# A change to a kernel

A Trainium2 kernel in raw Bass. Each change is traced through the code before it is run; then its result is given, and at the end why.

## The inputs

The reference program's inputs, by name, type and shape:

~~~text
x: float32 [8, 256, 128]
ctx_1024: float32 [8, 256, 128]
mask_Bx1xSxS2_ik1: int32 [8, 1, 256, 256]
L0_attn_w_qkv: float32 [384, 128]
L0_attn_w_out: float32 [128, 128]
L0_attn_fc_code: float32 [1, 16, 2, 8]
L0_xattn_igate_kernel: float32 [384, 4]
L0_xattn_igate_bias: float32 [4]
L0_xattn_fgate_kernel: float32 [384, 4]
L0_xattn_fgate_bias: float32 [4]
L0_xattn_rms_scale: float32 [32]
L0_ffn_W_fc: float32 [512, 128]
L0_ffn_ln_w: float32 [512]
L0_ffn_ln_b: float32 [512]
L0_ffn_W_proj: float32 [128, 512]
L1_attn_norm_w: float32 [128]
L1_attn_norm_b: float32 [128]
L1_attn_in_w: float32 [256, 128]
L1_attn_in_b: float32 [256]
L1_attn_conv_w: float32 [128, 1, 3]
L1_attn_conv_b: float32 [128]
L1_attn_dt_w: float32 [64, 128]
L1_attn_dt_b: float32 [64]
L1_attn_b_w: float32 [64, 128]
L1_attn_b_b: float32 [64]
L1_attn_c_w: float32 [64, 128]
L1_attn_c_b: float32 [64]
L1_attn_a_log: float32 [64]
L1_attn_d: float32 [128]
L1_attn_out_w: float32 [128, 192]
L1_attn_out_b: float32 [128]
L1_xattn_Wk: float32 [128, 128]
L1_xattn_bk: float32 [128]
L1_xattn_Wq: float32 [128, 128]
L1_xattn_bq: float32 [128]
L1_xattn_Wv: float32 [128, 128]
L1_xattn_bv: float32 [128]
L1_xattn_W1: float32 [128, 512]
L1_xattn_b1: float32 [512]
L1_xattn_W2: float32 [512, 128]
L1_xattn_b2: float32 [128]
L1_ffn_W_in: float32 [21840, 128]
L1_ffn_b_in: float32 [21840]
L1_ffn_W_out: float32 [128, 21840]
L2_attn_Wq: float32 [128, 128]
L2_attn_Wk: float32 [128, 128]
L2_attn_Wv: float32 [128, 128]
L2_attn_Wo: float32 [128, 128]
L2_xattn_Wv: float32 [8, 8]
L2_xattn_Wk: float32 [8, 8]
L2_xattn_Wq: float32 [8, 8]
L2_xattn_Wo: float32 [128, 128]
L2_xattn_bo: float32 [128]
L2_ffn_router_w: float32 [128, 8]
L2_ffn_router_b: float32 [8]
L2_ffn_sw1: float32 [128, 256]
L2_ffn_sb1: float32 [256]
L2_ffn_sw2: float32 [256, 128]
L2_ffn_sb2: float32 [128]
L2_ffn_rw1: float32 [8, 128, 256]
L2_ffn_rb1: float32 [8, 256]
L2_ffn_rw2: float32 [8, 256, 128]
L2_ffn_rb2: float32 [8, 128]
L3_attn_W_dq: float32 [32, 128]
L3_attn_W_uq: float32 [128, 32]
L3_attn_W_dkv: float32 [32, 128]
L3_attn_W_uk: float32 [128, 32]
L3_attn_W_uv: float32 [128, 32]
L3_attn_W_o: float32 [128, 128]
L3_xattn_Wq1: float32 [128, 128]
L3_xattn_Wk1: float32 [128, 128]
L3_xattn_Wv1: float32 [128, 128]
L3_xattn_Wq2: float32 [128, 128]
L3_xattn_Wk2: float32 [128, 128]
L3_xattn_Wv2: float32 [128, 128]
L3_xattn_fc1_w: float32 [128, 128]
L3_xattn_fc1_b: float32 [128]
L3_xattn_fc2_w: float32 [128, 128]
L3_xattn_fc2_b: float32 [128]
L3_xattn_ln1_g: float32 [128]
L3_xattn_ln1_b: float32 [128]
L3_xattn_ln2_g: float32 [128]
L3_xattn_ln2_b: float32 [128]
L3_xattn_ln3_g: float32 [128]
L3_xattn_ln3_b: float32 [128]
L3_ffn_w_ln1: float32 [128]
L3_ffn_Wq: float32 [128, 1024]
L3_ffn_Wkva: float32 [128, 48]
L3_ffn_Wkvb: float32 [16, 512]
L3_ffn_Wo: float32 [1024, 128]
L3_ffn_w_ln2: float32 [128]
L3_ffn_Wgate: float32 [128, 8]
L3_ffn_expert_bias: float32 [8]
L3_ffn_Wg: float32 [8, 128, 64]
L3_ffn_Wu: float32 [8, 128, 64]
L3_ffn_Wd: float32 [8, 64, 128]
L3_ffn_sWg: float32 [1, 128, 64]
L3_ffn_sWu: float32 [1, 128, 64]
L3_ffn_sWd: float32 [1, 64, 128]
~~~

## The kernel

This version passes the check below. Parts that the changes do not touch are left out, as marked.

~~~python
from contextlib import ExitStack
import numpy as np
import concourse.bass as bass
from concourse import mybir
F32 = mybir.dt.float32
BF16 = mybir.dt.bfloat16
I32 = mybir.dt.int32
U32 = mybir.dt.uint32
ALU = mybir.AluOpType
ACT = mybir.ActivationFunctionType
AX = mybir.AxisListType
P = 128
B = 8
T = 256
D = 128
NT = B * T // P
TILES = 4
COLS = TILES * P
TURNS = NT // TILES
# ... lines 20 to 22 left out
class Chain:
    def __init__(self, eng, sem, turn=0, per_turn=0):
        self.eng, self.sem, self.base, self.per_turn, self.n = eng, sem, turn * per_turn, per_turn, 0
    def __call__(self, step):
        self.n += 1
        step.then_inc(self.sem, 1)
        self.eng.wait_ge(self.sem, self.base + self.n)
    def end(self):
        assert self.n == self.per_turn, f"{self.sem} counts {self.n} steps in a turn"
def tiles_of(x, turn, j=None):
# ... lines 33 to 39 left out
        sem = lambda n: g.semaphore(nc, ctx, name + "_" + n)
# ... lines 41 to 60 left out
def normalise(v, g, t, dst):
    for j in range(TILES):
        n = bass.ds(t * TILES + j, 1)
        last = v.tensor_scalar(dst[:, j, :], tiles_of(g.x, t, j), g.moments[:, n, 0:1].rearrange("p n o -> p (n o)"),
                               g.rstd[:, n], ALU.subtract, ALU.mult)
    return last
def take_stats(v, g, t):
    for j in range(TILES):
        last = v.bn_stats(g.x_stats[:, bass.ds(t * TILES + j, 1), :].rearrange("p n s -> p (n s)"), tiles_of(g.x, t, j))
    return last
def layer0_attention(nc, g, w):
    HEAD, CODES = 8, 2
    SCALE = HEAD ** -0.5
    with ExitStack() as ctx:
        sb = lambda n, s, d=F32: ctx.enter_context(nc.sbuf_tensor("a0_" + n, s, d))
        ps = lambda n, s, d=F32: ctx.enter_context(nc.psum_tensor("a0_" + n, s, d))
        sem = lambda n: g.semaphore(nc, ctx, "a0_" + n)
        code_mix = sb("code_mix", [P, CODES, P])
        w_code = sb("w_code", [P, 2 * CODES, P])
        xn = sb("xn", [P, TILES, D])
        xnT = sb("xnT", [P, COLS])
# ... lines 82 to 92 left out
        ps_t = ps("ps_t", [P, COLS])
        ps_q = ps("ps_q", [P, CODES, COLS])
        ps_k = ps("ps_k", [P, CODES, COLS])
        ps_v = ps("ps_v", [P, COLS])
        ps_o = ps("ps_o", [P, TILES, D])
        steps, mixed, w_made, w_ready = sem("steps"), sem("mixed"), sem("w_made"), sem("w_ready")
        xn_ready, xT_made, xnT_ready = sem("xn_ready"), sem("xT_made"), sem("xnT_ready")
        qkv_made, q0_ready, max_ready = sem("qkv_made"), sem("q0_ready"), sem("max_ready")
        key_ready, qsub_ready, qexp_ready = sem("key_ready"), sem("qsub_ready"), sem("qexp_ready")
        mix_ready, out_made, added = sem("mix_ready"), sem("out_made"), sem("added")
# ... lines 103 to 106 left out
        def _(v):
# ... lines 108 to 122 left out
            def turn(t):
# ... lines 124 to 160 left out
        def _(pe):
# ... lines 162 to 167 left out
            def turn_tokens(t):
                pe.wait_ge(xn_ready, t + 1)
                for j in range(TILES):
                    last = pe.transpose(ps_t[:, j * P:(j + 1) * P], xn[:, j, :], g.ident)
                last.then_inc(xT_made, 1)
            def project(t):
                pe.wait_ge(xnT_ready, t + 1)
                pe.wait_ge(key_ready, t)
                for c in range(CODES):
                    last = pe.matmul(ps_k[:, c, :], w_code[:, CODES + c, :], xnT[:, :], start=True, stop=True)
                last.then_inc(k_made, 1)
                pe.wait_ge(qsub_ready, t)
                for c in range(CODES):
                    pe.matmul(ps_q[:, c, :], w_code[:, c, :], xnT[:, :], start=True, stop=True)
                pe.wait_ge(kv_ready, t)
                pe.matmul(ps_v[:, :], w["wvT"], xnT[:, :], start=True, stop=True).then_inc(qkv_made, 1)
# ... lines 184 to 197 left out
        def _(a):
            a.wait_ge(w_made, 1)
            a.activation(w_code[:, :, :], ps_o[:, :, :], ACT.Copy).then_inc(w_ready, 1)
            def copy_tokens(t):
                a.wait_ge(xT_made, t + 1)
                a.activation(xnT[:, :], ps_t[:, :], ACT.Copy).then_inc(xnT_ready, 1)
            def turn(t, is_last):
# ... lines 205 to 220 left out
def layer0_mlstm(nc, g, w):
    NH, HD = 4, 32
    V1 = HD + 1
    WIDE = T + P
    ALL = NT * P
    UNITS = B
# ... lines 227 to 230 left out
    with ExitStack() as ctx:
        sb = lambda n, s, d=F32: ctx.enter_context(nc.sbuf_tensor("x0_" + n, s, d))
        ps = lambda n, s, d=F32: ctx.enter_context(nc.psum_tensor("x0_" + n, s, d))
        sem = lambda n: g.semaphore(nc, ctx, "x0_" + n)
        v_ones = sb("v_ones", [P, NT, NH, V1])
        xn, xnT = sb("xn", [P, 2, TILES, D]), sb("xnT", [P, ALL])
# ... lines 237 to 250 left out
        ps_t = ps("ps_t", [P, COLS])
# ... lines 252 to 258 left out
        steps, v_ready = sem("steps"), sem("v_ready")
        xn_ready, xT_made, xnT_ready, gates_made = sem("xn_ready"), sem("xT_made"), sem("xnT_ready"), sem("gates_made")
# ... lines 261 to 283 left out
        def _(v):
# ... lines 285 to 288 left out
            def normalise_turn(t):
                if t >= 2:
                    v.wait_ge(xT_made, t - 1)
                for j in range(TILES):
                    n = t * TILES + j
                    last = v.tensor_scalar(xn[:, t % 2, j, :], g.x[:, n, :], g.moments[:, n, 0:1], g.rstd[:, n:n + 1],
                                           ALU.subtract, ALU.mult)
                last.then_inc(xn_ready, 1)
# ... lines 297 to 332 left out
            def weigh(n):
                v.wait_ge(decay_ready, n + 1)
                if n >= 2:
                    v.wait_ge(out_made, n - 1)
                for pair in range(NH // 2):
                    v.wait_ge(kq_made, 2 * n + pair + 1)
                    hh = slice(2 * pair, 2 * pair + 2)
                    v.scalar_tensor_tensor(weight[:, n % 2, hh, :], ps_kq[:, hh, 0:WIDE], HD ** -0.5, decay[:, n % 2, hh, :],
                                           ALU.mult, ALU.mult).then_inc(weighted, 1)
# ... lines 342 to 391 left out
        def _(pe):
            pe.wait_ge(g.loaded["L0_xattn"], 16)
            pe.wait_ge(g.loaded["context"], 32)
            def turn_tokens(t):
                pe.wait_ge(xn_ready, t + 1)
                if t >= 2:
                    pe.wait_ge(xnT_ready, t - 1)
                for j in range(TILES):
                    last = pe.transpose(ps_turn[t % 2][:, j * P:(j + 1) * P], xn[:, t % 2, j, :], g.ident)
                last.then_inc(xT_made, 1)
# ... lines 402 to 505 left out
def layer0_ternary_ffn(nc, g, w):
# ... lines 507 to 509 left out
    with ExitStack() as ctx:
        sb = lambda n, s, d=F32: ctx.enter_context(nc.sbuf_tensor("f0_" + n, s, d))
        ps = lambda n, s, d=F32: ctx.enter_context(nc.psum_tensor("f0_" + n, s, d))
        sem = lambda n: g.semaphore(nc, ctx, "f0_" + n)
        total, gamma = sb("total", [P, 2]), sb("gamma", [P, 2])
        ternary, negative = sb("ternary", [P, 2, HID]), sb("negative", [P, 2, HID])
        xn, xnT = sb("xn", [P, 2, TILES, D]), sb("xnT", [P, 2, COLS])
# ... lines 517 to 520 left out
        ps_t = ps("ps_t", [P, COLS])
# ... lines 522 to 524 left out
        xn_ready, xT_made, xnT_ready, h_made, gelu_ready = (
            sem(n) for n in ("xn_ready", "xT_made", "xnT_ready", "h_made", "gelu_ready"))
        stats_ready, root_ready, rstd_ready = sem("stats_ready"), sem("root_ready"), sem("rstd_ready")
        hn_ready, hT_made, hT_ready, out_made, added = (
            sem(n) for n in ("hn_ready", "hT_made", "hT_ready", "out_made", "added"))
        steps = sem("steps")
        block = ctx.enter_context(nc.Block())
        @block.vector
        def _(v):
# ... lines 534 to 539 left out
            def normalise_turn(t):
                if t >= 2:
                    v.wait_ge(xT_made, t - 1)
                normalise(v, g, t, xn[:, t % 2, :, :]).then_inc(xn_ready, 1)
            def copy_tokens(t):
                v.wait_ge(xT_made, t + 1)
                if t >= 2:
                    v.wait_ge(h_made, 2 * (t - 1))
                v.tensor_copy(xnT[:, t % 2, :], ps_t[:, :]).then_inc(xnT_ready, 1)
# ... lines 549 to 584 left out
            def add(t):
                v.wait_ge(out_made, t + 1)
                v.tensor_tensor(tiles_of(g.x, t), tiles_of(g.x, t), ps_o[:, :, :], ALU.add).then_inc(added, 1)
                v.wait_ge(added, t + 1)
                take_stats(v, g, t).then_inc(steps, 1)
# ... lines 590 to 596 left out
        def _(pe):
# ... lines 598 to 600 left out
            def turn_tokens(t):
                pe.wait_ge(xn_ready, t + 1)
                pe.wait_ge(xnT_ready, t)
                for j in range(TILES):
                    last = pe.transpose(ps_t[:, j * P:(j + 1) * P], xn[:, t % 2, j, :], g.ident)
                last.then_inc(xT_made, 1)
            def project(t, half):
                pe.wait_ge(xnT_ready, t + 1)
                if t >= 1:
                    pe.wait_ge(gelu_ready, 2 * (t - 1) + half + 1)
                for j in range(half * PAIR, (half + 1) * PAIR):
                    last = pe.matmul(ps_h[:, j, :], xnT[:, t % 2, j * P:(j + 1) * P], ternary[:, 0, :], start=True, stop=True)
                last.then_inc(h_made, 1)
# ... lines 614 to 662 left out
def layer1_state_space(nc, g, w):
    S = 64
    PAD = T + 2
    BIAS_K, BIAS_AT = 96, 32
    with ExitStack() as ctx:
        sb = lambda n, s, d=F32: ctx.enter_context(nc.sbuf_tensor("a1_" + n, s, d))
        ps = lambda n, s, d=F32: ctx.enter_context(nc.psum_tensor("a1_" + n, s, d))
        sem = lambda n: g.semaphore(nc, ctx, "a1_" + n)
# ... lines 671 to 673 left out
        xn, xnT = sb("xn", [P, TILES, D]), sb("xnT", [P, COLS])
# ... lines 675 to 680 left out
        ps_t, ps_x, ps_z, ps_dtc, ps_b = (ps(n, [P, COLS]) for n in ("ps_t", "ps_x", "ps_z", "ps_dtc", "ps_b"))
        ps_o = ps("ps_o", [P, TILES, D])
        prep, steps, rate_exp, act_steps = sem("prep"), sem("steps"), sem("rate_exp"), sem("act_steps")
        moments_ready, root_ready, x_ready, w_ready = sem("moments_ready"), sem("root_ready"), sem("x_ready"), sem("w_ready")
        xn_ready, xT_made, xnT_ready, xz_made, proj_ready, zT_ready, gates_made = (
            sem(n) for n in ("xn_ready", "xT_made", "xnT_ready", "xz_made", "proj_ready", "zT_ready", "gates_made"))
        soft_ready, dt_ready, decay_ready, tanh_ready, conv_ready, conv_tanh, y_ready, out_made, added, pads = (
# ... lines 688 to 735 left out
            def add(t):
                v.wait_ge(out_made, t + 1)
                v.tensor_tensor(tiles_of(g.x, t), tiles_of(g.x, t), ps_o[:, :, :], ALU.add).then_inc(added, 1)
                v.wait_ge(added, t + 1)
                step(take_stats(v, g, t))
# ... lines 741 to 771 left out
        def _(pe):
            pe.wait_ge(g.loaded["L1_attn"], 16)
            pe.wait_ge(w_ready, 2)
            def turn_tokens(t):
                pe.wait_ge(xn_ready, t + 1)
                for j in range(TILES):
                    last = pe.transpose(ps_t[:, j * P:(j + 1) * P], xn[:, j, :], g.ident)
                last.then_inc(xT_made, 1)
# ... lines 780 to 815 left out
        def _(a):
# ... lines 817 to 832 left out
            def turn(t, is_last):
# ... lines 834 to 854 left out
def attention16(nc, g, w, name, tag, scale, from_x, causal, values_from_x=False, tail=None):
    NH, HD = 16, 8
# ... lines 857 to 862 left out
    WIDE = T + P if causal else 2 * T
    PAIRS = NH // 2
    UNITS = B
    ALL = UNITS * PAIRS
    SIDE = 4
# ... lines 868 to 871 left out
    RINGS, HELD, KEPT = 4, 4, 4
    STACK_DMAS = 2 * len(PRODUCTS) + 1
    with ExitStack() as ctx:
        sb = lambda n, s, d=F32: ctx.enter_context(nc.sbuf_tensor(tag + n, s, d))
        ps = lambda n, s, d=F32: ctx.enter_context(nc.psum_tensor(tag + n, s, d))
        sem = lambda n: g.semaphore(nc, ctx, tag + n)
        xn, xnT = sb("xn", [P, HALVES, D]), sb("xnT", [P, T])
# ... lines 879 to 886 left out
        inverse, mixed = sb("inverse", [P, HALVES, SIDE]), sb("mixed", [P, 2, HALVES, NH, HD])
# ... lines 888 to 900 left out
        xn_ready, xT_made, q_made, k_made, v_made, split = (
            sem(n) for n in ("xn_ready", "xT_made", "q_made", "k_made", "v_made", "split"))
# ... lines 903 to 905 left out
        scored, max_ready, maxima_made, max_split = (sem(n) for n in ("scored", "max_ready", "maxima_made", "max_split"))
        shifted, exped, weighed, sums_ready = sem("shifted"), sem("exped"), sem("weighed"), sem("sums_ready")
        back_made, inverted, mixT_made, y_made, divided, added, stats_taken = (
            sem(n) for n in ("back_made", "inverted", "mixT_made", "y_made", "divided", "added", "stats_taken"))
        steps, pool_steps = sem("steps"), sem("pool_steps")
# ... lines 911 to 1007 left out
        def _(v):
# ... lines 1009 to 1016 left out
            def take_maxima(r):
# ... lines 1018 to 1041 left out
            def divide(n):
# ... lines 1043 to 1045 left out
                v.reciprocal(inverse[:, :, :], of[:, :, :, HD]).then_inc(inverted, 1)
                v.wait_ge(inverted, n + 1)
# ... lines 1048 to 1052 left out
            def add(u):
                of = slice(u * HALVES, (u + 1) * HALVES)
                if tail:
                    v.wait_ge(y_made, u + 1)
# ... lines 1057 to 1061 left out
                last.then_inc(y_taken if tail else added, 1)
                v.wait_ge(y_taken if tail else added, u + 1)
# ... lines 1064 to 1102 left out
        def _(pe):
# ... lines 1104 to 1116 left out
            def turn_tokens(u):
                out = take_side_bank("tokens", u)
                pe.wait_ge(xn_ready, u + 1)
                for half in range(HALVES):
                    last = pe.transpose(out[:, half * P:(half + 1) * P], xn[:, half, :], g.ident)
                last.then_inc(xT_made, 1)
            def project_queries(u):
                out = take_side_bank("q", u)
                pe.wait_ge(tokens_taken, u + 1)
                pe.matmul(out[:, 0:T], w["q"], xnT[:, :], start=True, stop=True).then_inc(q_made, 1)
            def project_keys(u):
                out = take_side_bank("k", u)
                pe.matmul(out[:, 0:T], w["k"], xnT[:, :] if from_x else context_of(u), start=True, stop=True).then_inc(k_made, 1)
            def project_values(u):
                out = take_side_bank("v", u)
                src = xnT[:, :] if values_from_x else context_of(u)
                for half in range(HALVES):
                    at = slice(half * P, (half + 1) * P)
                    last = pe.matmul(out[:, at], src[:, at], w["v"], start=True, stop="v_bias" not in w)
                    if "v_bias" in w:
                        last = pe.matmul(out[:, at], g.ones[0:1, 0:P], w["v_bias"], start=False, stop=True)
                last.then_inc(v_made, 1)
            def stack_of(of, u, p, i, at, n):
                return of[STACK * i:STACK * (i + 1), u % RINGS, p, at:at + n]
            def score(r):
                u, p = divmod(r, PAIRS)
                if p == 0:
                    pe.wait_ge(stacked[u % 2], (u // 2 + 1) * STACK_DMAS * 16)
                    if u < RINGS:
                        pe.wait_ge(constant_rows[u], 48)
                if r >= 2:
                    pe.wait_ge(max_ready, r - 1)
                for half, out in enumerate((slice(0, P), slice(P, WIDE)) if causal else (slice(0, T), slice(T, WIDE))):
                    for i in range(2):
                        pe.matmul(ps_s[:, r % 2, i, out], stack_of(queries, u, p, i, half * P, P),
                                  stack_of(keys, u, p, i, 0, out.stop - out.start), start=half == 0, stop=False)
            def shift(r):
# ... lines 1154 to 1156 left out
                if r >= 1:
                    pe.wait_ge(exped, r)
                for half, out in enumerate((slice(0, T), slice(T, WIDE))):
# ... lines 1160 to 1163 left out
            def hide(banks, u, kind):
                if causal:
                    for part in range(2):
                        for i in range(2):
                            rows = slice(STACK * i, STACK * (i + 1))
                            last = pe.matmul(by_parts(banks[:, i, 0:WIDE]), eyes[rows, part, :],
# ... lines 1170 to 1175 left out
            def weigh(n):
                u, group = divmod(n, GROUPS)
                out = take_sum_bank("weigh", n)
                pe.wait_ge(exped, 2 * n + 2)
# ... lines 1180 to 1205 left out
            def project_out(u):
# ... lines 1207 to 1212 left out
                last.then_inc(y_made, 1)
            for slot in slots:
# ... lines 1215 to 1217 left out
                if pair_at(slot) is not None:
                    score(slot)
# ... lines 1220 to 1223 left out
                if pair_at(slot) is not None:
                    hide(ps_s[:, slot % 2, :, :], slot // PAIRS, 0).then_inc(scored, 1)
# ... lines 1226 to 1233 left out
                if tokens_in(slot) is not None:
                    turn_tokens(tokens_in(slot))
# ... lines 1236 to 1239 left out
                if v_in(slot) is not None:
                    project_values(v_in(slot))
                if weighed_in(r) is not None:
                    weigh(weighed_in(r))
# ... lines 1244 to 1268 left out
        def _(a):
            a.wait_ge(g.loaded[name], 16)
            def take_tokens(u):
                a.wait_ge(xT_made, u + 1)
                if u >= 1:
                    a.wait_ge(v_made, u)
                a.activation(xnT[:, :], ps_p[:, 0:T], ACT.Copy).then_inc(tokens_taken, 1)
# ... lines 1276 to 1281 left out
            def take_values(u):
                a.wait_ge(v_made, u + 1)
                if u == 0:
                    a.wait_ge(ones_ready, 1)
                if u >= KEPT:
                    a.wait_ge(weighed, (u - KEPT + 1) * GROUPS)
                a.activation(v_ones[:, u % KEPT, :, :, 0:HD].rearrange("p j h d -> p (j h) d"),
                             ps_p[:, 0:T].rearrange("p (n d) -> p n d", d=HD), ACT.Copy).then_inc(v_taken, 1)
            def take_probs(r):
# ... lines 1291 to 1293 left out
                a.activation(probs[:, r % HELD, :, :], ps_z[:, :, 0:WIDE], ACT.Exp, scale=scale).then_inc(exped, 1)
            def take_sums(n):
# ... lines 1296 to 1298 left out
                a.activation(sumsT[:, n % 2, :], ps_o[:, 0:T], ACT.Copy).then_inc(sums_ready, 1)
            def take_mixed(u):
                a.wait_ge(mixT_made, u + 1)
                a.activation(mixT[:, u, :], ps_p[:, 0:T], ACT.Copy).then_inc(mix_taken, 1)
# ... lines 1303 to 1306 left out
            for slot in slots:
# ... lines 1308 to 1320 left out
                if v_in(slot) is not None:
                    take_values(v_in(slot))
# ... lines 1323 to 1336 left out
def layer3_latent_attention(nc, g, w):
    with ExitStack() as ctx:
        sb = lambda n, s, d=F32: ctx.enter_context(nc.sbuf_tensor("a3_" + n, s, d))
        sem = lambda n: g.semaphore(nc, ctx, "a3_" + n)
        wide, narrow, values = sb("wide", [P, P]), sb("narrow", [32, P]), sb("v_eff", [32, P])
# ... lines 1342 to 1344 left out
        with ExitStack() as psums, nc.Block() as block:
            ps_w = psums.enter_context(nc.psum_tensor("a3_ps_w", [P, 4, 512], F32))
            @block.tensor
            def _(pe):
# ... lines 1349 to 1355 left out
                pe.matmul(ps_w[:, 0, 0:P], w["dkv"], narrow[:, :], start=True, stop=True)
                pe.matmul(ps_w[:, 1, 0:P], w["dkv"], values[:, :], start=True, stop=True).then_inc(third_made, 1)
            @block.vector
            def _(v):
                v.wait_ge(first_made, 1)
                v.tensor_copy(w_q[:, :], ps_w[:, 0, 0:P])
                v.tensor_copy(wide[:, :], ps_w[:, 1, 0:P])
                v.tensor_copy(values[:, :], ps_w[0:32, 2, 0:P]).then_inc(first_ready, 1)
                v.wait_ge(second_made, 1)
                v.tensor_copy(narrow[:, :], ps_w[0:32, 3, 0:P]).then_inc(second_ready, 1)
                v.wait_ge(third_made, 1)
                v.tensor_copy(w_k[:, :], ps_w[:, 0, 0:P])
                v.tensor_copy(w_v[:, :], ps_w[:, 1, 0:P]).then_inc(third_ready, 1)
                v.wait_ge(third_ready, 1)
        weights = dict(w, q=w_q[:, :], k=w_k[:, :], v=w_v[:, :])
        attention16(nc, g, weights, "L3_attn", "a3_", 8 ** -0.5, from_x=True, causal=("mask", "mask", "maskT", "maskT"),
                    values_from_x=True)
def layer2_attention(nc, g, w):
    SCALE = D ** -0.5
    WIDE = T + P
    with ExitStack() as ctx:
        sb = lambda n, s, d=F32: ctx.enter_context(nc.sbuf_tensor("a2_" + n, s, d))
# ... lines 1378 to 1385 stand in the diff
        ps_s, ps_pT = ps("ps_s", [P, TILES, T]), ps("ps_pT", [P, SEQS, 512])
        (w_made, w_ready, xn_ready, xT_made, xnT_ready, qkv_made, qk_ready, v_ready, scored, max_ready, exped,
# ... lines 1388 to 1393 stand in the diff
            v.wait_ge(g.loaded["L2_attn"], 16)
            v.tensor_copy(ident16[:, :], g.ident)
# ... lines 1396 to 1427 stand in the diff
            pe.matmul(ps_t[:, 0:D], w["wvT"], w["wo"], start=True, stop=True).then_inc(w_made, 1)
# ... lines 1429 to 1448 stand in the diff
                        n = (half + 1) * P
# ... lines 1450 to 1494 stand in the diff
    for j in range(TILES):
        last = v.max(top[:, j, :], probs[:, j, 0:E])
    step(last)
    step(v.memset(top[:, :, 2:8], -1.0))
    v.memset(scratch[:, :], 0.0)
    for j in range(TILES):
        last = v.match_replace(rest[:, j, :], top[:, j, :], probs[:, j, :], -2.0)
    step(last)
    step(v.tensor_tensor(chosen[:, :, :], rest[:, :, 0:E], probs[:, :, 0:E], ALU.not_equal))
    step(v.tensor_tensor(chosen[:, :, :], chosen[:, :, :], probs[:, :, 0:E], ALU.mult))
TOP_TWO_STEPS = 5
def layer2_experts(nc, g, w):
    E, CH = 8, 2
    ITEMS = E + 1
    CHUNKS = ITEMS * CH
    with ExitStack() as ctx:
        sb = lambda n, s, d=F32: ctx.enter_context(nc.sbuf_tensor("f2_" + n, s, d))
        ps = lambda n, s, d=F32: ctx.enter_context(nc.psum_tensor("f2_" + n, s, d))
        sem = lambda n: g.semaphore(nc, ctx, "f2_" + n)
        xn, xnT = sb("xn", [P, TILES, D]), sb("xnT", [P, COLS])
        peak, total, scratch = sb("peak", [P, TILES]), sb("total", [P, TILES]), sb("scratch", [P, 1])
        top, chosen = sb("top", [P, TILES, 8]), sb("chosen", [P, TILES, E])
        probs, rest = sb("probs", [P, TILES, E + 6]), sb("rest", [P, TILES, E + 6])
        chosenT = sb("chosenT", [E, COLS])
        hT = sb("hT", [P, 4, COLS])
        ps_t, ps_r = ps("ps_t", [P, COLS]), ps("ps_r", [P, TILES, E])
        ps_h, ps_y = ps("ps_h", [P, 2, COLS]), ps("ps_y", [P, 2, TILES, D])
        (xn_ready, xT_made, xnT_ready, routed, shifted, exped, chosen_ready, chosenT_made, chosenT_ready,
         up_made, gelu_ready, down_made, added, steps, padded) = (
            sem(n) for n in ("xn_ready", "xT_made", "xnT_ready", "routed", "shifted", "exped", "chosen_ready",
                             "chosenT_made", "chosenT_ready", "up_made", "gelu_ready", "down_made", "added", "steps", "padded"))
# ... lines 1526 to 1528 left out
        def _(v):
            v.memset(probs[:, :, E:E + 6], -1.0).then_inc(padded, 1)
            v.wait_ge(padded, 1)
            def turn(t, is_last):
                step = Chain(v, steps, t, TOP_TWO_STEPS + 5)
# ... lines 1534 to 1536 left out
                v.wait_ge(exped, t + 1)
                step(v.tensor_reduce(total[:, :], probs[:, :, 0:E], AX.X, ALU.add))
                step(v.reciprocal(total[:, :], total[:, :]))
# ... lines 1540 to 1542 left out
                if not is_last:
                    v.wait_ge(xT_made, t + 1)
                    normalise(v, g, t + 1, xn).then_inc(xn_ready, 1)
                for e in range(ITEMS):
                    v.wait_ge(down_made, t * ITEMS + e + 1)
                    if e > 0:
                        v.wait_ge(added, t * ITEMS + e)
# ... lines 1550 to 1555 left out
                    last.then_inc(added, 1)
                v.wait_ge(added, (t + 1) * ITEMS)
                step(take_stats(v, g, t))
                step.end()
            normalise(v, g, 0, xn).then_inc(xn_ready, 1)
            with v.Fori(0, TURNS - 1) as t:
                turn(t, False)
            turn(TURNS - 1, True)
        @block.tensor
        def _(pe):
            pe.wait_ge(g.loaded["L2_ffn"], 16)
            def up(t, i):
                pe.wait_ge(gelu_ready, t * CHUNKS + max(i - 1, 0))
                pe.matmul(ps_h[:, i % 2, :], w["up"][:, i * P:(i + 1) * P], xnT[:, :], start=True, stop=True).then_inc(up_made, 1)
            def down(t, e):
                pe.wait_ge(gelu_ready, t * CHUNKS + CH * (e + 1))
                pe.wait_ge(added, t * ITEMS + max(e - 1, 0))
# ... lines 1573 to 1584 left out
            def turn_tokens(t):
                pe.wait_ge(xn_ready, t + 1)
                pe.wait_ge(chosenT_ready, t)
                for j in range(TILES):
                    last = pe.transpose(ps_t[:, j * P:(j + 1) * P], xn[:, j, :], g.ident)
                last.then_inc(xT_made, 1)
            def turn(t, is_last):
                pe.wait_ge(xnT_ready, t + 1)
                pe.wait_ge(shifted, t)
                for j in range(TILES):
                    pe.matmul(ps_r[:, j, :], xnT[:, j * P:(j + 1) * P], w["router"], start=True, stop=False)
                    last = pe.matmul(ps_r[:, j, :], g.ones[0:1, 0:P], w["router_b"], start=False, stop=True)
                last.then_inc(routed, 1)
                for e in range(ITEMS + 1):
# ... lines 1599 to 1601 left out
                    if e == 5:
                        pe.wait_ge(chosen_ready, t + 1)
                        for j in range(TILES):
                            last = pe.matmul(ps_t[0:E, j * P:(j + 1) * P], chosen[:, j, :], g.ident, start=True, stop=True)
                        last.then_inc(chosenT_made, 1)
                    if e == E and not is_last:
                        turn_tokens(t + 1)
                    if e > 0:
                        down(t, e - 1)
            turn_tokens(0)
            with pe.Fori(0, TURNS - 1) as t:
                turn(t, False)
            turn(TURNS - 1, True)
        @block.scalar
        def _(a):
            a.wait_ge(g.loaded["L2_ffn"], 16)
            def copy_tokens(t):
                a.wait_ge(xT_made, t + 1)
                a.wait_ge(up_made, t * CHUNKS)
                a.activation(xnT[:, :], ps_t[:, :], ACT.Copy).then_inc(xnT_ready, 1)
            def turn(t, is_last):
                for i in range(CHUNKS):
# ... lines 1624 to 1626 left out
                    if i == 1:
                        a.wait_ge(shifted, t + 1)
                        a.activation(probs[:, :, 0:E], probs[:, :, 0:E], ACT.Exp).then_inc(exped, 1)
                    if i == 12:
                        a.wait_ge(chosenT_made, t + 1)
                        a.activation(chosenT[:, :], ps_t[0:E, :], ACT.Copy).then_inc(chosenT_ready, 1)
                if not is_last:
                    copy_tokens(t + 1)
            copy_tokens(0)
            with a.Fori(0, TURNS - 1) as t:
                turn(t, False)
            turn(TURNS - 1, True)
def layer3_block(nc, g, w):
# ... lines 1640 to 1642 left out
    UNITS = B
    ITEMS = [(kind, u) for kind in (SELF, CROSS, MLP) for u in range(UNITS)]
    AGES = 4
    KEPT = 4
    SLOTS = range(len(ITEMS) + AGES - 1)
    with ExitStack() as ctx:
        sb = lambda n, s, d=F32: ctx.enter_context(nc.sbuf_tensor("x3_" + n, s, d))
        ps = lambda n, s, d=F32: ctx.enter_context(nc.psum_tensor("x3_" + n, s, d))
        sem = lambda n: g.semaphore(nc, ctx, "x3_" + n)
        tokens, tokensT = sb("tokens", [P, UNITS * HALVES, D]), sb("tokensT", [P, 2, T])
        qk, values = sb("qk", [P, 2, 2, T]), sb("values", [P, KEPT, HALVES, D])
# ... lines 1654 to 1656 left out
        scores, probsT = sb("scores", [P, 2, HALVES, T]), sb("probsT", [P, 2, 512])
        minus_max, sums, inverse = (sb(n, [P, UNITS * HALVES]) for n in ("minus_max", "sums", "inverse"))
# ... lines 1659 to 1661 left out
        ps_t, ps_a, ps_v, ps_p, ps_z, ps_c = (ps(n, [P, 512]) for n in ("ps_t", "ps_a", "ps_v", "ps_p", "ps_z", "ps_c"))
        ps_s = ps("ps_s", [P, 2, HALVES, T])
        ready = [sem(f"ready{kind}") for kind in (SELF, CROSS, MLP)]
        (tT_made, tT_ready, qkv_made, qk_ready, v_ready, scored, counted, count_made, counts_ready, mask_ready,
         max_ready, exped, pT_made, pT_ready, z_made, attended, var_ready, rstd_ready, h_made, h_ready, y_made, y_added,
         x_added, stats_taken, steps, pool_steps, const_ready) = (
            sem(n) for n in ("tT_made", "tT_ready", "qkv_made", "qk_ready", "v_ready", "scored", "counted", "count_made",
                             "counts_ready", "mask_ready", "max_ready", "exped", "pT_made", "pT_ready", "z_made", "attended",
                             "var_ready", "rstd_ready", "h_made", "h_ready", "y_made", "y_added", "x_added", "stats_taken",
                             "steps", "pool_steps", "const_ready"))
# ... lines 1672 to 1688 left out
        def _(pool):
# ... lines 1690 to 1692 left out
            step = Chain(pool, pool_steps)
            def invert(n):
                u = ITEMS[n][1]
                pool.wait_ge(var_ready, measured.index(n) + 1)
                step(pool.tensor_tensor(rstd[:, tiles(u)], moments[:, tiles(u), 1], g.eps.broadcast_to([P, HALVES]), ALU.add))
                pool.tensor_tensor(rstd[:, tiles(u)], rstd[:, tiles(u)], exponent[:, :], ALU.pow).then_inc(rstd_ready, 1)
# ... lines 1699 to 1706 left out
            for slot in SLOTS:
                if attends_at(slot - 1) is not None and ITEMS[slot - 1][0] == SELF:
                    make_mask(slot - 1)
                if mlp_at(slot - 1) is not None:
                    invert(slot - 1)
                if attends_at(slot - 2) is not None:
                    invert(slot - 2)
        @block.vector
        def _(v):
            step = Chain(v, steps)
# ... lines 1717 to 1722 left out
            def count_keys(n):
                i = att_no[n]
                v.wait_ge(scored, i + 1)
# ... lines 1726 to 1733 left out
            def mask_scores(n):
# ... lines 1735 to 1741 left out
                if i >= 2:
                    v.wait_ge(pT_made, i - 1)
# ... lines 1744 to 1753 left out
            def add_attended(n):
                i, u = att_no[n], ITEMS[n][1]
                v.wait_ge(exped, i + 1)
# ... lines 1757 to 1765 left out
            def add_mlp(n):
                i, u = mlp_no[n], ITEMS[n][1]
                v.wait_ge(y_made, i + 1)
# ... lines 1769 to 1818 left out
        def _(pe):
# ... lines 1820 to 1828 left out
            def wait_for_first_bank(n):
                if attends_at(n - 1) is not None:
                    pe.wait_ge(qk_ready, att_no[n - 1] + 1)
                elif mlp_at(n - 1) is not None:
                    pe.wait_ge(h_ready, mlp_no[n - 1] + 1)
            def project(n):
# ... lines 1835 to 1837 left out
                if att_no[n] >= 1:
                    pe.wait_ge(v_ready, att_no[n])
# ... lines 1840 to 1845 left out
                last.then_inc(qkv_made, 1)
            def score(n):
                i = att_no[n]
                pe.wait_ge(qk_ready, i + 1)
                if i >= 2:
                    pe.wait_ge(max_ready, i - 1)
                for half in range(HALVES):
                    last = pe.matmul(ps_s[:, i % 2, half, :], qk[:, i % 2, 0, half * P:(half + 1) * P], qk[:, i % 2, 1, :],
                                     start=True, stop=True)
                last.then_inc(scored, 1)
# ... lines 1856 to 1861 left out
            def turn_probs(n):
                i, kind = att_no[n], ITEMS[n][0]
                pe.wait_ge(exped, i + 1)
                if i >= 1:
                    pe.wait_ge(pT_ready, i)
                for half in range(HALVES):
                    for q in range(half if kind == SELF else 0, HALVES):
                        last = pe.transpose(ps_p[:, half * T + q * P:half * T + (q + 1) * P],
                                            scores[:, i % 2, q, half * P:(half + 1) * P], g.ident)
                last.then_inc(pT_made, 1)
# ... lines 1872 to 1879 left out
            def weigh(n):
                i, kind = att_no[n], ITEMS[n][0]
                pe.wait_ge(pT_ready, i + 1)
                pe.wait_ge(v_ready, i + 1)
                wait_for_sums_bank(n)
                for q in range(HALVES):
                    halves = range(q + 1) if kind == SELF else range(HALVES)
                    for half in halves:
                        last = pe.matmul(ps_z[:, q * D:(q + 1) * D], probsT[:, i % 2, half * T + q * P:half * T + (q + 1) * P],
                                         values[:, i % KEPT, half, :], start=half == 0, stop=half == halves[-1])
                last.then_inc(z_made, 1)
# ... lines 1891 to 1924 left out
        def _(a):
# ... lines 1926 to 1930 left out
            def take_projections(n):
                i = att_no[n]
                a.wait_ge(qkv_made, i + 1)
                if i >= 2:
                    a.wait_ge(scored, i - 1)
                a.activation(qk[:, i % 2, :, :].rearrange("p i t -> p (i t)"), ps_a[:, :], ACT.Copy).then_inc(qk_ready, 1)
                if i >= KEPT:
                    a.wait_ge(z_made, i - KEPT + 1)
                a.activation(values[:, i % KEPT, :, :].rearrange("p j d -> p (j d)"), ps_v[:, 0:T], ACT.Copy).then_inc(v_ready, 1)
            def exponentials(n):
                i, u = att_no[n], ITEMS[n][1]
                a.wait_ge(max_ready, i + 1)
                for half in range(HALVES):
                    j = u * HALVES + half
                    last = a.activation(scores[:, i % 2, half, :], scores[:, i % 2, half, :], ACT.Exp, scale=SCALE,
                                        bias=minus_max[:, j:j + 1], accum_out=sums[:, j:j + 1])
                last.then_inc(exped, 1)
# ... lines 1948 to 1973 left out
def layer1_trees(nc, g, w):
    Q = HALVES * TREES
    UNITS = B
    CHUNKS = [max(n // P, 1) for n in WIDTHS]
    ROWS = [min(n, P) for n in WIDTHS]
    ALL = sum(CHUNKS)
    LOW = DEPTH + 1 - DENSE
    OUT = FAN * D
    KEPT = 5
    STEPS = range(UNITS + 1)
    with ExitStack() as ctx:
        sb = lambda n, s, d=F32: ctx.enter_context(nc.sbuf_tensor("f1_" + n, s, d))
        ps = lambda n, s, d=F32: ctx.enter_context(nc.psum_tensor("f1_" + n, s, d))
        sem = lambda n: g.semaphore(nc, ctx, "f1_" + n)
        xn, xnT = sb("xn", [P, KEPT, HALVES, D]), sb("xnT", [P, T])
# ... lines 1989 to 1998 left out
        ps_t, ps_in, ps_d, ps_o = ps("ps_t", [P, 512]), ps("ps_in", [P, 3, 512]), ps("ps_d", [P, 4, D]), ps("ps_o", [P, LOW, 4, D])
        (xn_ready, xT_made, xnT_ready, in_made, act_ready, masked, mT_made, mT_ready, index_ready, dots_ready,
         low_ready, scaled, dense_summed, summed, dense_added, stats_taken, steps) = (
            sem(n) for n in ("xn_ready", "xT_made", "xnT_ready", "in_made", "act_ready", "masked", "mT_made", "mT_ready",
                             "index_ready", "dots_ready", "low_ready", "scaled", "dense_summed", "summed", "dense_added",
                             "stats_taken", "steps"))
        added = [sem(f"added{low}") for low in range(LOW)]
# ... lines 2006 to 2051 left out
        def _(v):
# ... lines 2053 to 2119 left out
            def dots(low, u, j):
                v.wait_ge(gathered_in(u, j), (u // 2 * LOW + low + 1) * TREES * 16)
                sums = low_act[:, u % 2, trees_of(j), :]
# ... lines 2123 to 2185 left out
        def _(pe):
# ... lines 2187 to 2194 left out
            def project(u, j):
# ... lines 2196 to 2332 left out
def layer3_rotary(nc, g, w, hid, hid_stats):
    NH, PLAIN, HD, LATENTS = 16, 32, 64, 16
    PAIRS = NH // 2
    WIDE = T + P
    UNITS = B
    ALL = UNITS * PAIRS
    SIDE = 4
# ... lines 2340 to 2344 left out
    with ExitStack() as ctx:
        sb = lambda n, s, d=F32: ctx.enter_context(nc.sbuf_tensor("r3_" + n, s, d))
        ps = lambda n, s, d=F32: ctx.enter_context(nc.psum_tensor("r3_" + n, s, d))
        sem = lambda n: g.semaphore(nc, ctx, "r3_" + n)
        halves16 = sb("halves16", [P, 5 * P], BF16)
        w_q, w_vo = sb("w_q", [P, NH, HD]), sb("w_vo", [P, 2, D])
# ... lines 2351 to 2357 left out
        inverse, mixed = sb("inverse", [P, HALVES, SIDE]), sb("mixed", [P, 2, HALVES, NH * LATENTS])
# ... lines 2359 to 2368 left out
        scored, max_ready, maxima_made, rows_copied, rows_stored = (
            sem(n) for n in ("scored", "max_ready", "maxima_made", "rows_copied", "rows_stored"))
        shifted, exped, weighed, sums_ready = sem("shifted"), sem("exped"), sem("weighed"), sem("sums_ready")
        back_made, inverted, mixT_made, y_made, back_taken, summed = (
            sem(n) for n in ("back_made", "inverted", "mixT_made", "y_made", "back_taken", "summed"))
        pool_steps, steps = sem("pool_steps"), sem("steps")
# ... lines 2375 to 2442 left out
        def _(v):
# ... lines 2444 to 2478 left out
            def take_maxima(r):
                u, p = divmod(r, PAIRS)
                v.wait_ge(scored, r + 1)
                if p == 0 and u >= 2:
                    v.wait_ge(maxima_made, u - 1)
                peaks = minus_max[:, u % 2, :, p:p + PAIRS + 1:PAIRS]
                v.tensor_reduce(peaks[:, 0, :], ps_s[:, :, 0:P], AX.X, ALU.max, negate=True)
                v.tensor_reduce(peaks[:, 1, :], ps_s[:, :, P:WIDE], AX.X, ALU.max, negate=True).then_inc(max_ready, 1)
# ... lines 2487 to 2530 left out
        def _(pe):
# ... lines 2532 to 2556 left out
            def turn_tokens(u):
                out = take_projection_bank("features", u)
                pe.wait_ge(scaled_ready, u + 1)
                for half in range(HALVES):
                    last = pe.transpose(out[:, half * P:(half + 1) * P], scaled[:, half, :], g.ident)
                last.then_inc(features_made, 1)
# ... lines 2563 to 2578 left out
            def score(r):
                u, p = divmod(r, PAIRS)
                pe.wait_ge(keys_turned, u + 1)
                pe.wait_ge(queries_turned, r + 1)
                if r >= 1:
                    pe.wait_ge(max_ready, r)
                for out, q, n in ((slice(0, P), 0, P), (slice(P, WIDE), P, T)):
                    for i in range(2):
                        rows = slice(HD * i, HD * (i + 1))
                        pe.matmul(ps_s[:, i, out], queries[rows, u % RINGS, p, q:q + P], keys[rows, u % RINGS, 0:n],
                                  start=q == 0, stop=False)
# ... lines 2590 to 2609 left out
            def weigh(n):
# ... lines 2611 to 2729 left out
def layer3_routed(nc, g, w, hid, hid_stats):
    E, HIDDEN, CHUNKS = 8, 64, 5
    ALL = E * HIDDEN
    WIDTH = (E + 1) * HIDDEN
    with ExitStack() as ctx:
        sb = lambda n, s, d=F32: ctx.enter_context(nc.sbuf_tensor("e3_" + n, s, d))
        ps = lambda n, s, d=F32: ctx.enter_context(nc.psum_tensor("e3_" + n, s, d))
        sem = lambda n: g.semaphore(nc, ctx, "e3_" + n)
# ... lines 2738 to 2746 left out
        ps_t, ps_y = ps("ps_t", [P, 2, 512]), ps("ps_y", [P, 512])
        ps_router = ps_y[:, 0:NT * E].rearrange("p (n e) -> p n e", n=NT)
        power_ready, rms_ready, scaled_ready, xT_made, xT_ready = (
            sem(n) for n in ("power_ready", "rms_ready", "scaled_ready", "xT_made", "xT_ready"))
# ... lines 2751 to 2754 left out
        hT_made, hT_ready, y_made, added, padded, steps, pool_steps = (
# ... lines 2756 to 2820 left out
            def add(n):
                v.wait_ge(y_made, n + 1)
                v.tensor_tensor(g.x[:, n, :], g.x[:, n, :], ps_y[:, 0:D], ALU.add).then_inc(added, 1)
# ... lines 2824 to 3179 left out
~~~

## The check

Each version is built for the chip and then run in the instruction-level simulator with its race detector on. The run must end, and the outputs must be finite and agree with the reference within bounds. A version can fail by a data race, a semaphore race, a deadlock, NaN or inf, wrong values, a read of memory that it has not written, or a refusal by the build. The simulator fills memory that was never written with NaN and refuses most reads of bytes that still belong to an earlier tile.

## Change 1, to the kernel above

~~~diff
--- before.py
+++ after.py
@@ -1378,8 +1378,8 @@
         ps = lambda n, s, d=F32: ctx.enter_context(nc.psum_tensor("a2_" + n, s, d))
         sem = lambda n: g.semaphore(nc, ctx, "a2_" + n)
         w_vo, ident16, mask16 = sb("w_vo", [P, D]), sb("ident16", [P, P], BF16), sb("mask16", [P, P], BF16)
-        xn, xnT = sb("xn", [P, TILES, D]), sb("xnT", [P, COLS])
-        qk, values = sb("qk", [P, 2, COLS]), sb("values", [P, TILES, D])
+        xn, xnT = sb("xn", [P, TILES, D]), sb("xnT", [P, 2, COLS])
+        qk, values = sb("qk", [P, 2, COLS]), sb("values", [P, 2, TILES, D])
         minus_max, sums, inverse = sb("minus_max", [P, TILES]), sb("sums", [P, TILES]), sb("inverse", [P, TILES])
         probs, probsT = sb("probs", [P, TILES, T]), sb("probsT", [P, SEQS, WIDE])
         ps_t, ps_qk, ps_v = ps("ps_t", [P, COLS]), ps("ps_qk", [P, 2, COLS]), ps("ps_v", [P, TILES, D])
@@ -1388,6 +1388,7 @@
          pT_made, pT_ready, y_made, added, steps) = (
             sem(n) for n in ("w_made", "w_ready", "xn_ready", "xT_made", "xnT_ready", "qkv_made", "qk_ready", "v_ready",
                              "scored", "max_ready", "exped", "pT_made", "pT_ready", "y_made", "added", "steps"))
+        v_made, inverted = sem("v_made"), sem("inverted")
         block = ctx.enter_context(nc.Block())
         @block.vector
         def _(v):
@@ -1396,32 +1397,52 @@
             v.tensor_copy(mask16[:, :], w["mask"])
             v.wait_ge(w_made, 1)
             v.tensor_copy(w_vo[:, :], ps_t[:, 0:D]).then_inc(w_ready, 1)
-            def turn(t, is_last):
-                step = Chain(v, steps, t, 3)
-                v.wait_ge(qkv_made, t + 1)
-                v.tensor_copy(values[:, :, :], ps_v[:, :, :]).then_inc(v_ready, 1)
-                if not is_last:
-                    normalise(v, g, t + 1, xn).then_inc(xn_ready, 1)
+            step = Chain(v, steps)
+            def normalise_turn(t):
+                if t >= 1:
+                    v.wait_ge(xT_made, t)
+                normalise(v, g, t, xn).then_inc(xn_ready, 1)
+            def take_values(t):
+                v.wait_ge(v_made, t + 1)
+                if t >= 2:
+                    v.wait_ge(y_made, t - 1)
+                v.tensor_copy(values[:, t % 2, :, :], ps_v[:, :, :]).then_inc(v_ready, 1)
+            def take_maxima(t):
                 v.wait_ge(scored, t + 1)
+                if t >= 1:
+                    v.wait_ge(inverted, t)
                 tiles = ps_s[:, :, :].rearrange("p (s j) k -> p s j k", s=SEQS)
                 peaks = minus_max[:, :].rearrange("p (s j) -> p s j", s=SEQS)
                 v.tensor_reduce(peaks[:, :, 0], tiles[:, :, 0, 0:P], AX.X, ALU.max)
                 step(v.tensor_reduce(peaks[:, :, 1], tiles[:, :, 1, :], AX.X, ALU.max))
                 v.tensor_scalar(minus_max[:, :], minus_max[:, :], -SCALE, None, ALU.mult).then_inc(max_ready, 1)
+            def invert(t):
                 v.wait_ge(exped, t + 1)
-                step(v.reciprocal(inverse[:, :], sums[:, :]))
+                if t >= 1:
+                    v.wait_ge(added, t)
+                v.reciprocal(inverse[:, :], sums[:, :]).then_inc(inverted, 1)
+            def add(t):
                 v.wait_ge(y_made, t + 1)
+                v.wait_ge(inverted, t + 1)
                 for j in range(TILES):
                     last = v.scalar_tensor_tensor(tiles_of(g.x, t, j), ps_v[:, j, :], inverse[:, j:j + 1], tiles_of(g.x, t, j),
                                                   ALU.mult, ALU.add)
                 last.then_inc(added, 1)
                 v.wait_ge(added, t + 1)
                 step(take_stats(v, g, t))
-                step.end()
-            normalise(v, g, 0, xn).then_inc(xn_ready, 1)
-            with v.Fori(0, TURNS - 1) as t:
-                turn(t, False)
-            turn(TURNS - 1, True)
+            normalise_turn(0)
+            take_values(0)
+            normalise_turn(1)
+            for t in range(TURNS):
+                take_maxima(t)
+                if t >= 1:
+                    add(t - 1)
+                if t + 2 < TURNS:
+                    normalise_turn(t + 2)
+                if t + 1 < TURNS:
+                    take_values(t + 1)
+                invert(t)
+            add(TURNS - 1)
         @block.tensor
         def _(pe):
             pe.wait_ge(g.loaded["L2_attn"], 16)
@@ -1429,20 +1450,29 @@
             pe.wait_ge(w_ready, 1)
             def turn_tokens(t):
                 pe.wait_ge(xn_ready, t + 1)
+                if t >= 1:
+                    pe.wait_ge(xnT_ready, t)
                 for j in range(TILES):
                     last = pe.transpose(ps_t[:, j * P:(j + 1) * P], xn[:, j, :], g.ident)
                 last.then_inc(xT_made, 1)
-            def turn(t, is_last):
+            def project(t):
                 pe.wait_ge(xnT_ready, t + 1)
-                pe.wait_ge(added, t)
-                pe.matmul(ps_qk[:, 0, :], w["wq"], xnT[:, :], start=True, stop=True)
-                pe.matmul(ps_qk[:, 1, :], w["wk"], xnT[:, :], start=True, stop=True)
+                if t >= 1:
+                    pe.wait_ge(qk_ready, t)
+                pe.matmul(ps_qk[:, 0, :], w["wq"], xnT[:, t % 2, :], start=True, stop=True)
+                pe.matmul(ps_qk[:, 1, :], w["wk"], xnT[:, t % 2, :], start=True, stop=True).then_inc(qkv_made, 1)
+            def project_values(t):
+                if t >= 2:
+                    pe.wait_ge(added, t - 1)
+                if t >= 1:
+                    pe.wait_ge(v_ready, t)
                 for j in range(TILES):
-                    last = pe.matmul(ps_v[:, j, :], xnT[:, j * P:(j + 1) * P], w_vo[:, :], start=True, stop=True)
-                last.then_inc(qkv_made, 1)
-                if not is_last:
-                    turn_tokens(t + 1)
+                    last = pe.matmul(ps_v[:, j, :], xnT[:, t % 2, j * P:(j + 1) * P], w_vo[:, :], start=True, stop=True)
+                last.then_inc(v_made, 1)
+            def score(t):
                 pe.wait_ge(qk_ready, t + 1)
+                if t >= 1:
+                    pe.wait_ge(exped, t)
                 for s in range(SEQS):
                     for half in range(HALVES):
                         j = s * HALVES + half
@@ -1450,45 +1480,77 @@
                         pe.matmul(ps_s[:, j, 0:n], qk[:, 0, j * P:(j + 1) * P], qk[:, 1, s * T:s * T + n], start=True, stop=False)
                         last = pe.matmul(ps_s[:, j, n - P:n], ident16[:, :], mask16[:, :], start=False, stop=True)
                 last.then_inc(scored, 1)
+            def turn_probs(t):
                 pe.wait_ge(exped, t + 1)
+                if t >= 1:
+                    pe.wait_ge(pT_ready, t)
                 for s in range(SEQS):
                     for at, j, k in ((0, 0, 0), (P, 1, 0), (T, 1, P)):
                         last = pe.transpose(ps_pT[:, s, at:at + P], probs[:, s * HALVES + j, k:k + P], g.ident)
                 last.then_inc(pT_made, 1)
+            def weigh(t):
                 pe.wait_ge(pT_ready, t + 1)
-                pe.wait_ge(v_ready, t + 1)
+                pe.wait_ge(v_ready, min(t + 2, TURNS))
+                if t >= 1:
+                    pe.wait_ge(added, t)
                 for s in range(SEQS):
                     j = s * HALVES
-                    pe.matmul(ps_v[:, j, :], probsT[:, s, 0:P], values[:, j, :], start=True, stop=True)
-                    pe.matmul(ps_v[:, j + 1, :], probsT[:, s, P:T], values[:, j, :], start=True, stop=False)
-                    last = pe.matmul(ps_v[:, j + 1, :], probsT[:, s, T:WIDE], values[:, j + 1, :], start=False, stop=True)
+                    pe.matmul(ps_v[:, j, :], probsT[:, s, 0:P], values[:, t % 2, j, :], start=True, stop=True)
+                    pe.matmul(ps_v[:, j + 1, :], probsT[:, s, P:T], values[:, t % 2, j, :], start=True, stop=False)
+                    last = pe.matmul(ps_v[:, j + 1, :], probsT[:, s, T:WIDE], values[:, t % 2, j + 1, :], start=False, stop=True)
                 last.then_inc(y_made, 1)
             turn_tokens(0)
-            with pe.Fori(0, TURNS - 1) as t:
-                turn(t, False)
-            turn(TURNS - 1, True)
+            project(0)
+            project_values(0)
+            turn_tokens(1)
+            for t in range(TURNS):
+                score(t)
+                if t >= 1:
+                    weigh(t - 1)
+                if t + 1 < TURNS:
+                    project(t + 1)
+                if t + 2 < TURNS:
+                    turn_tokens(t + 2)
+                if t + 1 < TURNS:
+                    project_values(t + 1)
+                turn_probs(t)
+            weigh(TURNS - 1)
         @block.scalar
         def _(a):
             def copy_tokens(t):
                 a.wait_ge(xT_made, t + 1)
-                a.activation(xnT[:, :], ps_t[:, :], ACT.Copy).then_inc(xnT_ready, 1)
-            def turn(t, is_last):
+                if t >= 2:
+                    a.wait_ge(v_made, t - 1)
+                a.activation(xnT[:, t % 2, :], ps_t[:, :], ACT.Copy).then_inc(xnT_ready, 1)
+            def take_projections(t):
                 a.wait_ge(qkv_made, t + 1)
+                if t >= 1:
+                    a.wait_ge(scored, t)
                 a.activation(qk[:, :, :], ps_qk[:, :, :], ACT.Copy).then_inc(qk_ready, 1)
-                if not is_last:
-                    copy_tokens(t + 1)
+            def exponentials(t):
                 a.wait_ge(max_ready, t + 1)
+                if t >= 1:
+                    a.wait_ge(pT_made, t)
                 for j in range(TILES):
                     n = (j % HALVES + 1) * P
                     last = a.activation(probs[:, j, 0:n], ps_s[:, j, 0:n], ACT.Exp, scale=SCALE,
                                         bias=minus_max[:, j:j + 1], accum_out=sums[:, j:j + 1])
                 last.then_inc(exped, 1)
+            def copy_probs(t):
                 a.wait_ge(pT_made, t + 1)
+                if t >= 1:
+                    a.wait_ge(y_made, t)
                 a.activation(probsT[:, :, :], ps_pT[:, :, 0:WIDE], ACT.Copy).then_inc(pT_ready, 1)
             copy_tokens(0)
-            with a.Fori(0, TURNS - 1) as t:
-                turn(t, False)
-            turn(TURNS - 1, True)
+            take_projections(0)
+            copy_tokens(1)
+            for t in range(TURNS):
+                exponentials(t)
+                if t + 1 < TURNS:
+                    take_projections(t + 1)
+                if t + 2 < TURNS:
+                    copy_tokens(t + 2)
+                copy_probs(t)
 def top_two(v, step, scratch, probs, top, rest, chosen):
     E = chosen.shape[2]
     v.memset(scratch[:, :], 0.0)
~~~

### Trace

1. The hunks, in order.
- Buffers: `xnT` becomes `[P, 2, COLS]` and `values` becomes `[P, 2, TILES, D]`. Each grows by 2 KiB per partition. PSUM declarations are unchanged.
- Semaphores: `v_made` and `inverted` are added.
- Vector: `turn` is split into `normalise_turn`, `take_values`, `take_maxima`, `invert` and `add`. One `Chain(v, steps)` serves the whole layer, and the loop is unrolled.
- Tensor: `turn` is split into `project`, `project_values`, `score`, `turn_probs` and `weigh`, skewed across turns.
- Scalar: `turn` is split into `take_projections`, `exponentials` and `copy_probs`, with `copy_tokens` two turns ahead.

2. Sizes. NT = 16, so TURNS = 4 and the indices are 0..3. `ps_t` takes 1 bank, `ps_qk` 2, `ps_v` 1 (4 x 128 fp32), `ps_s` 2 if T = 256, and `ps_pT` 2 when SEQS = 2 (COLS/T), which makes 8 as before. The SBUF total cannot be formed from the printed lines; the growth is 4 KiB. The new operands have the old shapes after the `t % 2` index, so each matmul still writes at most one bank.

3. Is there a wait cycle? The first trips go as follows.
- PE does tokens 0, project 0, values 0, then tokens 1, which needs `xn_ready` 2.
- Vector reaches `normalise_turn(1)` after `take_values(0)` (`v_made` 1) and `xT_made` 1. Both come earlier on PE.
- Scalar copies tokens 0, takes projections 0 and copies tokens 1 (`xT_made` 2).
- PE score 0 then needs `qk_ready` 1, and vector maxima 0 gives `max_ready` 1.
- Exponentials 0 run. PE project 1 needs `xnT_ready` 2 and `qk_ready` 1, both given before.
- Tokens 2 needs `xn_ready` 3, and `normalise_turn(2)` follows maxima 0 without needing anything later.
- Values 1 needs `v_ready` 1. `turn_probs(0)` needs `exped` 1.

4. The middle trip, t = 1.
- Score 1 needs `qk_ready` 2 (scalar after exponentials 0, `qkv_made` 2, `scored` 1) and `exped` 1.
- Weigh 0 needs `pT_ready` 1 and `v_ready` 2. Vector's `take_values(1)` precedes `invert(0)` and needs only `v_made` 2.
- Scalar's `copy_probs(0)` stands behind `copy_tokens(2)`, which needs `xT_made` 3 and `v_made` 1. PE issues tokens 2 before `turn_probs(0)`, so this closes.
- Vector maxima 1 needs `scored` 2 and `inverted` 1; add 0 needs `y_made` 1; `normalise_turn(3)` needs `xT_made` 3. PE tokens 3 then receives `xn_ready` 4.
- PE values 2 needs `added` 1 and `v_ready` 2. `turn_probs(1)` needs `exped` 2, which follows `max_ready` 2, and maxima 1 stands before add 0.
- `copy_probs(1)` needs `y_made` 1, given by weigh 0, which precedes `turn_probs(1)` on PE.

5. The last trips.
- At t = 2: score 3 later needs `qk_ready` 4, from scalar's `take_projections(3)` (`qkv_made` 4, `scored` 3). Weigh 1 needs `v_ready` 3 and `added` 1. Values 3 needs `added` 2, given by add 1 after `y_made` 2.
- At t = 3: weigh 2 needs `v_ready` `min(4, 4)` = 4 and `added` 2. `take_values(3)` needs `v_made` 4 and `y_made` 2.
- Finally, weigh 3 needs `v_ready` `min(5, 4)` = 4, `added` 3 and `pT_ready` 4. Add 2 precedes `invert(3)`, so `added` 3 arrives. Add 3 needs `y_made` 4 and `inverted` 4. Every wait is met.

6. `ps_v` has two uses: projected values and weighted sums. Can they overlap? The PE order is values 0, values 1, weigh 0, values 2, weigh 1, values 3, weigh 2, weigh 3.
- Values 1 waits `v_ready` 1, so `take_values(0)` has read.
- Weigh 0 waits `v_ready` 2, so `take_values(1)` has read. This is the reason for `min(t + 2, TURNS)`.
- Values 2 waits `pe.wait_ge(added, t - 1)` = 1, so add 0 has read the sums.
- Weigh 1 waits `v_ready` 3, values 3 waits `added` 2, weigh 2 waits `v_ready` 4, and weigh 3 waits `added` 3.
The Trainium skill's PSUM page calls simultaneous access by two engines to a bank and quadrant an error, reads included; here each write is separated from the read on both sides.

7. The other PSUM banks.
- `ps_t`: tokens t waits `xnT_ready` t. The start-up product in `ps_t` is copied before `w_ready`, which PE awaits.
- `ps_qk`: project t waits `qk_ready` t.
- `ps_s`: score t waits `exped` t. Vector reads it after `scored`, and scalar reads only after `max_ready`, so those two do not meet either.
- `ps_pT`: `turn_probs(t)` waits `pT_ready` t.
Accumulation groups in `ps_s` and `ps_v` still run start, then add, consecutively. A later `start` in the `ps_v` bank clears bits only after the earlier group is complete.

8. SBUF reuse.
- `xnT[t % 2]`: copy 2 overwrites slot 0 after `v_made` 1. Project 0 precedes values 0 on PE, and the tensor engine page says MATMULs complete in program order. Copy 3 waits `v_made` 2.
- `values[t % 2]`: `take_values(2)` waits `y_made` 1, so weigh 0 has read. `take_values(3)` waits 2.
- `xn` waits `xT_made` t. `qk` waits `scored` t. `probs` waits `pT_made` t. `probsT` waits `y_made` t.

9. Do the single-buffered `minus_max`, `sums` and `inverse` survive the skew? `take_maxima(t)` waits `inverted` t. `invert(t-1)` had waited `exped` t, so exponentials t-1 have finished with `minus_max` and written `sums`. Exponentials t overwrite `sums` only after `max_ready` t+1, which follows `inverted` t, so `sums` is read first. `invert(t)` overwrites `inverse` after `v.wait_ge(added, t)`, so add t-1 has read it. Add's scalar operand `inverse` has an explicit `inverted` wait, which covers the stale read between adjacent Vector instructions that the Vector page warns of.

10. Values and residual. Add t changes only the `g.x` tiles of turn t, long after normalise t read them; the normalise ahead reads other tiles. `take_stats` writes `x_stats`, while normalise uses `moments` and `rstd`. Add follows `added` with its statistics. Python integers in `bass.ds` appeared already in the old turn 0 and last turn calls.

11. Semaphores. Each has one incrementing engine: `v_made`, `qkv_made` and `y_made` from PE, `inverted` and `added` from vector. `Chain(v, steps)` has base 0 and counts 1, 2, 3 continuously, with a wait directly after each increment; `end()` is no longer called, so `per_turn` 0 asserts nothing. In the t loop it alternates between `take_maxima` and `add`, each ending at its own count. `inverted` has its threshold met by one count only.

12. No fault stands. The riskiest access is the double use of `ps_v`, above all weigh t beside `take_values(t+1)`. It is closed by `pe.wait_ge(v_ready, min(t + 2, TURNS))`, with `added` on the other side. The remaining doubt is the left-out SBUF total. The forecast is that it passes.

Verdict before the run: it passes the check (chance of passing: 91 in 100).

### Result

The version passed the check.

## Why change 1 passed

A near version failed with a data race:

~~~text
PsumBankConflict: PSUM bank conflict (core 0): PE WRITE(a2_ps_v) and the earlier DVE READ(a2_ps_v) both use PSUM bank 3, partitions 0-31, and nothing orders them: the earlier instruction is DVE instruction #2481 and engine PE is only synchronized with DVE instructions through #2477.
[cut]
~~~

From that version to this one:

~~~diff
--- before.py
+++ after.py
@@ -1492,4 +1492,6 @@
                 pe.wait_ge(pT_ready, t + 1)
                 pe.wait_ge(v_ready, min(t + 2, TURNS))
+                if t >= 1:
+                    pe.wait_ge(added, t)
                 for s in range(SEQS):
                     j = s * HALVES
~~~

`ps_v` is one PSUM bank with two uses: projected values, and the sums of `weigh`. The likeliest place to break is a sum written by the tensor engine while `add` of the turn before is still reading the bank.

For turns 1 and 2 another wait already covers this. `project_values(2)` waits `added` 1 and `project_values(3)` waits `added` 2, and each is issued before `weigh(1)` and `weigh(2)`. Nothing stands so before `weigh(3)`. Its `v_ready` wait is `min(5, 4)` = 4, met by `take_values(3)`. Its `pT_ready` 4 goes back through `exped` 4 to `max_ready` 4, and `take_maxima(3)` comes before `add(2)` on the vector engine. Only `pe.wait_ge(added, t)`, here 3, puts `weigh(3)` after `add(2)`.

The near version lacks exactly those two lines. Its message has a PE write and an earlier DVE read of `a2_ps_v` in bank 3, with PE synchronized through #2477 and not #2481. It names no turn; the pair is likely `weigh(3)` against `add(2)`.

The deciding rule is in the message and in the Trainium skill's PSUM page: two engines on one bank and quadrant need an order. A simulator pass shows nothing further about the chip.

The trace in hindsight. The forecast was right. Step 6 decided it: it listed the PE order and recorded "weigh 3 waits `added` 3", the wait the near version lacked. It did not note that the wait is needed only there; for turns 1 and 2 the waits in `project_values` already suffice. Step 12 put the `v_ready` wait first and left `added` as "the other side".

Step 2 stated its bank count under a condition, since the definition of `SEQS` is left out. The pass settles the SBUF doubt that steps 2 and 12 left open: the build found space.

To carry over. When a loop is skewed and one PSUM bank serves two uses, list every write to the bank in issue order and check the last turn separately: a wait supplied by a neighbouring stage disappears when that stage has no further turn.
